# A change to a kernel

A Trainium2 kernel in raw Bass. Each change is traced through the code before it is run; then its result is given, and at the end why.

## The inputs

From the reference program:

~~~python
kernel_name = 'mk_rec_standalone_d1_rec_r8_b161b8'
~~~

The reference program's inputs, by name, type and shape:

~~~text
r_goby_idx: int32 [2048]
r_is_indel: int32 [2048]
r_matches_ref: int32 [2048]
r_from_seq: int32 [2048, 64]
r_to_seq: int32 [2048, 64]
r_count_fwd: int32 [2048]
r_count_rev: int32 [2048]
r_nwf_numbers: int32 [11, 2048, 32]
r_nwf_freqs: int32 [11, 2048, 32]
L0_rec_goby_emb: float32 [100, 4]
L0_rec_bool_emb: float32 [2, 2]
L0_rec_count_emb: float32 [12500, 5]
L0_rec_base_emb: float32 [85, 6]
L0_rec_seq_Wx: float32 [6, 256]
L0_rec_seq_Wh: float32 [64, 256]
L0_rec_seq_b: float32 [256]
L0_rec_nwf_num_emb: float32 [6, 1000, 4]
L0_rec_nwf_freq_emb: float32 [6, 1000, 4]
L0_rec_nwf_Wx: float32 [6, 8, 32]
L0_rec_nwf_Wh: float32 [6, 8, 32]
L0_rec_nwf_b: float32 [6, 32]
L0_rec_reduce_W: float32 [234, 64]
L0_rec_reduce_b: float32 [64]
~~~

## The kernel

This version passes the check below. Parts that the changes do not touch are left out, as marked.

~~~python
from contextlib import ExitStack
import numpy as np
import concourse.bass as bass
from concourse import mybir
F32 = mybir.dt.float32
BF16 = mybir.dt.bfloat16
I32 = mybir.dt.int32
I16 = mybir.dt.int16
ALU = mybir.AluOpType
ACT = mybir.ActivationFunctionType
P = 128
B = 2048
SLOTS = B // P
LANES = P
SEQ_T, NWF_T = 64, 32
SEQ_H, SEQ_E, VOCAB = 64, 6, 85
NWF_H, NWF_E, NWF_ROWS = 8, 8, 1000
FEATURES = 11
SETS = [(0, 2), (2, 2), (4, 2), (6, 2), (8, 1), (9, 2)]
NSETS = len(SETS)
OUT = 64
GATES = [(0, ACT.Sigmoid), (2, ACT.Tanh), (1, ACT.Sigmoid), (3, ACT.Sigmoid)]
CH = 512
CELLS = [("seq", 0, 0), ("seq", 0, 1), ("seq", 0, 2), ("nwf", None, 0), ("seq", 0, 3), ("seq", 1, 0),
         ("seq", 1, 1), ("nwf", None, 1), ("seq", 1, 2), ("seq", 1, 3), ("nwf", None, 2)]
NC = len(CELLS)
SEQ_SLOTS = [k for k, x in enumerate(CELLS) if x[0] == "seq"]
NWF_SLOTS = [k for k, x in enumerate(CELLS) if x[0] == "nwf"]
NWF_CELLS = [(0, 512), (512, 512), (1024, 384)]
UNITS = []
for _m, (_f, _n) in enumerate(SETS):
    for _ty in range(2):
        for _q in ([(0, 1), (2, 3)] if _n == 2 else [(0, 1, 2, 3)]):
            UNITS.append((_ty, _m, _q))
NU = len(UNITS)
SEQ_UNITS = [(0, 0), (0, 1), (1, 0), (1, 1)]
NS = len(SEQ_UNITS)
SEQ_UNIT_SLOTS = [CELLS.index(("seq", p, 2 * c + 1)) for p, c in SEQ_UNITS]
STORED_AS = [FEATURES * ty + 2 * m - (m == 5) + (q[0] // 2) for ty, m, q in UNITS]
SET_END = [max(u for u, x in enumerate(UNITS) if x[1] == m) for m in range(NSETS)]
# ... lines 41 to 46 stand in the diff
        self.i, self.times, self.plus = i, times, plus
    def count(self, each, more, per=1):
        if self.i is None:
            return (each * self.plus + more) // per
        return self.i * (self.times * each // per) + (each * self.plus + more) // per
    @property
    def parity(self):
        return self.plus % 2
    @property
    def slots(self):
        if self.i is None and self.plus == 0:
            return SEQ_SLOTS
        if self.i is None and self.plus == NWF_T:
            return NWF_SLOTS
        return list(range(NC))
    @property
    def lookups(self):
        return self.i is not None or self.plus < NWF_T
    @property
    def seq_lookups(self):
        return self.i is not None or self.plus < SEQ_T // 2 - 1
def at_least(eng, sem, value):
    if isinstance(value, int) and value <= 0:
        return
    eng.wait_ge(sem, value)
def unit_of(r, u):
    return (NU * r.plus + u) % RING
def build(nc, goby_idx, is_indel, matches_ref, from_seq, to_seq, count_fwd, count_rev, numbers, freqs,
          goby_emb, bool_emb, count_emb, base_emb, seq_Wx, seq_Wh, seq_b, num_emb, freq_emb,
          nwf_Wx, nwf_Wh, nwf_b, reduce_W, reduce_b, consts, out):
    ctx = ExitStack()
    with ctx:
        def sb(name, shape, dt, stack=ctx):
            return stack.enter_context(nc.sbuf_tensor(name, shape, dt))
        def sem(name):
            return ctx.enter_context(nc.semaphore(name))
# ... lines 83 to 88 stand in the diff
        nwf_hx_all = sb("nwf_hx", [P, 2, 2, FEATURES * LANES], F32)
# ... lines 90 to 108 stand in the diff
        seq_onehot_used = sem("seq_onehot_used")
        seq_x_done = sem("seq_x_done")
        def seqs(r, q, more=0):
            return r.count(NS, q + 1 + more + NS)
        def load_tokens(sp, r, q, seq_step):
            par, c = SEQ_UNITS[q]
            at_least(sp, seq_onehot_ready, 2 * seqs(r, q, -2))
            sp.dma_start(tok[:, q % 2, :],
                         tok_dram[bass.ds(seq_step + par, 1), 4 * c:4 * c + 4, :, :, :]
                         .rearrange("t h z o l -> t (h z o l)")
                         .to_broadcast([P, 4 * CH])).then_inc(tokens_here[q % 2], 16)
        def seq_compare(dve, r, q):
            at_least(dve, tokens_here[q % 2], r.count(16 * NS, 16 * (q - q % 2 + 2 + NS), 2))
            for n in range(2):
                at_least(dve, seq_onehot_used, 2 * seqs(r, q, -1) + n - 1)
                nc.vector.tensor_scalar(seq_onehot[:, n, :], tok[:, q % 2, :],
                                        cst[:, C_SEQ + n:C_SEQ + n + 1], None,
                                        ALU.is_equal).then_inc(seq_onehot_ready, 1)
        def seq_products(pe, r, q):
            at_least(pe, seq_x_done, seqs(r, q, -1))
            for part in range(2):
                at_least(pe, seq_onehot_ready, 2 * seqs(r, q, -1) + part + 1)
                view = seq_onehot[:, part, :].rearrange("p (c h z l) -> p c h z l", c=2, h=2, z=2)
                for z, row in ((0, 64), (1, 0)):
                    for i in range(2):
                        last = nc.tensor.matmul(sx_ps[row + 32 * i:row + 32 * i + 32, :], seq_tab[:, part, :],
                                                view[:, i, :, z, :], start=(part == 0), stop=(part == 1))
                last.then_inc(seq_onehot_used, 1)
        def store_seq_x(act, r, q):
            par, pair = SEQ_UNITS[q]
            at_least(act, seq_onehot_used, 2 * seqs(r, q))
            for z, row in ((0, 64), (1, 0)):
                for i in range(2):
                    at = (2 * pair + i) * CH
# ... lines 143 to 152 stand in the diff
        wrap = sb("wrap", [P, nidx], I16, prep)
        dig = [sb(f"dig{k}", [P, nidx], BF16, prep) for k in range(2)]
        turned = [sb(f"turned{k}", [P, nidx], BF16, prep) for k in range(2)]
        ident_bf = sb("ident_bf", [P, P], BF16, prep)
        tab_f = sb("tab_f", [P, 2 * NSETS + 2, 32], F32, prep)
        tab_r = sb("tab_r", [P, 2 * NSETS + 2, 32], F32, prep)
        tab_p = sb("tab_p", [P, 3, 2 * NSETS + 2, 32], BF16, prep)
        base_p = sb("base_p", [P, 2, 32], F32, prep)
        few_in = sb("few_in", [P, 5, SLOTS], I32, prep)
        few_f = sb("few_f", [P, 5, SLOTS], F32, prep)
        tp = [prep.enter_context(nc.psum_tensor(f"tp{n}", [P, 4, LANES], BF16)) for n in range(4)]
# ... lines 164 to 171 left out
        s_out_w = sem("s_out_w")
# ... lines 173 to 175 left out
        s_digits = sem("s_digits")
        s_turned = sem("s_turned")
        s_evicted = sem("s_evicted")
        s_stored = [sem(f"s_stored{k}") for k in range(2)]
        s_chain = sem("s_chain")
        PASSES = [(0, "seq"), (1, "seq"), (2, "low"), (2, "high"), (3, "low"), (3, "high")]
        GROUPS = [2] * 2 + [FEATURES] * 4
        STORES = [2] * 2 + [4] * 4
        groups_before = [sum(GROUPS[:n]) for n in range(len(PASSES) + 1)]
        def stores_before(n):
            return sum(STORES[m] for m in range(n) if m % 2 == n % 2)
        def turned_at(n, grp):
            flat = turned[n % 2][:, :]
            if n < 2:
                return flat[:, grp * CH:(grp + 1) * CH].rearrange("p (q l) -> p q l", q=4)
            if grp == 8:
# ... lines 192 to 197 stand in the diff
            for row, rows, w in ((hrow, SEQ_H, seq_Wh), (xrow, SEQ_E, seq_Wx), (xrow + SEQ_E, 1, seq_b[None, :])):
                weight_dmas.append((seq_w[row:row + rows, z, :, :].rearrange("p g u -> p (g u)"), w))
        for s in range(8):
            for base, w in ((0, nwf_Wh), (64, nwf_Wx)):
                weight_dmas.append((nwf_rows[base + 8 * s:base + 8 * s + 8, :, :].rearrange(
                    "p (m g) u -> p m (g u)", m=NSETS), w.rearrange("m d c -> d m c")))
        for ty, src in enumerate((num_emb, freq_emb)):
            for m in range(NSETS):
                t = tab_f[:, 2 * m + ty, :].rearrange("p (a d) -> p a d", d=4)
                table_dmas.append((t[:, 0:7, :], src[m, 0:7 * P, :].rearrange("(a b) d -> b a d", b=P)))
                table_dmas.append((t[0:NWF_ROWS - 7 * P, 7, :], src[m, 7 * P:NWF_ROWS, :]))
        cut = P - VOCAB
        for dst, src in ((tab_f[0:VOCAB, 2 * NSETS, 0:SEQ_E], base_emb),
                         (tab_f[VOCAB:P, 2 * NSETS, 0:SEQ_E], base_emb[0:cut, :]),
# ... lines 212 to 226 stand in the diff
                at, width = ((0, 4), (4, 2), (6, 2), (8, 5), (13, 5))[n]
                nc.gpsimd.indirect_dma_start(
# ... lines 229 to 236 stand in the diff
                for n, src in enumerate((goby_idx, is_indel, matches_ref, count_fwd, count_rev)):
                    sp.dma_start(few_in[:, n, :], src.rearrange("(b s) -> b s", s=SLOTS)).then_inc(s_few, 16)
                for k, src in enumerate((from_seq, to_seq)):
                    sp.dma_start(seq_in[k], src.rearrange("(b s) t -> b (s t)", s=SLOTS)).then_inc(s_in[k], 16)
                sp.dma_start(cst[:, :], consts).then_inc(s_cst, 16)
# ... lines 242 to 287 stand in the diff
                pool.wait_ge(s_small_set, 1)
                nc.gpsimd.memset(small_rows[:, :, 18:19], 1.0).then_inc(s_small_set, 1)
                for p in range(2):
                    for z in range(2):
                        last = nc.gpsimd.memset(seq_hx[p][z][:, :], 0.0)
                last.then_inc(s_state, 1)
                nc.gpsimd.memset(nwf_c[:, :], 0.0)
# ... lines 295 to 300 stand in the diff
                def link(ins):
                    chain[0] += 1
# ... lines 303 to 308 stand in the diff
                    link(nc.vector.tensor_scalar(wrap, near, 0.0, float(rows), ALU.is_lt, ALU.mult))
                    link(nc.vector.tensor_tensor(near, near, wrap, ALU.add))
                dve.wait_ge(s_few, 16 * 5)
                for n, rows in enumerate((100, 2, 2, 12500, 12500)):
                    in_range(few_f[:, n, :], few_idx[:, n, :], few_in[:, n, :], rows)
# ... lines 314 to 316 left out
                for n, (k, kind) in enumerate(PASSES):
                    w = SLOTS * SEQ_T if k < 2 else nidx
                    if kind != "high":
                        dve.wait_ge(s_in[k], 16)
                        in_range(near[:, 0:w], wrap[:, 0:w], seq_in[k] if k < 2 else nwf_in[k - 2],
                                 VOCAB if k < 2 else NWF_ROWS)
                    if n >= 2:
                        dve.wait_ge(s_turned, groups_before[n - 1])
                    digit = near
                    if kind != "seq":
                        link(nc.vector.tensor_scalar(wrap[:, 0:w], near[:, 0:w], 127 if kind == "low" else 896, None,
                                                     ALU.bitwise_and))
# ... lines 329 to 337 stand in the diff
                for part in range(3):
                    link(nc.vector.tensor_copy(tab_p[:, part, :, :], left[:, :, :]))
                    if part < 2:
                        link(nc.vector.tensor_tensor(rest[:, :, :], left[:, :, :], tab_p[:, part, :, :], ALU.subtract))
                    left, rest = rest, left
                nc.vector.tensor_copy(tab[:, :, :, :], tab_p[:, :, 0:2 * NSETS, :])
                for n in range(2):
                    one, other = tab_p[:, n, 2 * NSETS + n, :], tab_p[:, n + 1, 2 * NSETS + n, :]
                    link(nc.vector.tensor_scalar(base_p[:, n, :], one, cst[:, C_FIRST + 2 * n:C_FIRST + 2 * n + 1],
                                                 None, ALU.mult))
                    nc.vector.scalar_tensor_tensor(out=seq_tab[:, n, :], in0=other,
# ... lines 349 to 355 stand in the diff
                for n in range(len(PASSES)):
                    pe.wait_ge(s_digits, n + 1)
                    for grp in range(GROUPS[n]):
                        at = groups_before[n] + grp
                        if at >= 4:
                            pe.wait_ge(s_evicted, at - 3)
                        for q in range(4):
                            block_at = (4 * grp + q) * P
                            last = nc.tensor.transpose(tp[at % 4][:, q, :], dig[n % 2][:, block_at:block_at + P],
# ... lines 365 to 371 stand in the diff
        low = sb("low", [P, RING, 4 * CH], BF16, work)
        high = sb("high", [P, RING, CH], BF16, work)
        onehot = sb("onehot", [P, RING, 4 * CH], BF16, work)
        kept = sb("kept", [P, RING, CH], F32, work)
        gates = [[sb(f"gate{g}{p}", [P, CH], F32, work) for p in range(2)] for g in range(4)]
        ig = sb("ig", [P, 2, CH], F32, work)
        tanh_c = sb("tanh_c", [P, 2, CH], F32, work)
        g_ps = [work.enter_context(nc.psum_tensor(f"g_ps{g}", [P, CH], F32)) for g in range(4)]
        e_ps = [work.enter_context(nc.psum_tensor(f"e_ps{n}", [P, CH], F32)) for n in range(2)]
        x_ps = work.enter_context(nc.psum_tensor("x_ps", [P, CH], F32))
        low_here = [sem(f"low_here{n}") for n in range(2)]
        high_here = [sem(f"high_here{n}") for n in range(2)]
        onehot_ready = sem("onehot_ready")
        looked_up = sem("looked_up")
# ... lines 386 to 393 stand in the diff
        c_scaled = sem("c_scaled")
        c_ready = sem("c_ready")
# ... lines 396 to 401 stand in the diff
        y_summed = sem("y_summed")
        y_ready = sem("y_ready")
        y_stored = sem("y_stored")
        def cell_number(r, k, more=0, each=1, plus=0):
            if r.i is not None:
                return r.count(each * NC, each * (k + 1 - len(NWF_SLOTS) + more) + plus)
            if k not in r.slots:
                return 0
            earlier = NC * r.plus - len(NWF_SLOTS) if r.plus else 0
            return each * (earlier + r.slots.index(k) + 1 + more) + plus
# ... lines 412 to 417 left out
        def before(r):
            return Round(r.i, r.times, r.plus - 1)
        def has_before(r):
            return r.i is not None or r.plus > 0
        def cell_cols(cell):
            kind, _, c = cell
            return (c * CH, CH) if kind == "seq" else NWF_CELLS[c]
        def cell_sets(c):
            return [m for m, (f, n) in enumerate(SETS) if NWF_CELLS[c][0] <= f * LANES < sum(NWF_CELLS[c])]
# ... lines 427 to 440 stand in the diff
                at_least(sp, onehot_ready, units(r, 2 * k + 1, -RING))
                sp.dma_start(low[:, at:at + 2, :],
                             low_dram[bass.ds(step, 1), both, :, :].rearrange("t u r c -> t u (r c)")
                             .to_broadcast([P, 2, 4 * CH])).then_inc(low_here[pair], 16)
                at_least(sp, kept_ready, units(r, 2 * k + 1, -RING))
                for g in range(4):
                    sp.dma_start(high[32 * g:32 * g + 32, at:at + 2, :],
                                 high_dram[bass.ds(step, 1), both, g, :]
                                 .to_broadcast([32, 2, CH])).then_inc(high_here[pair], 16)
# ... lines 450 to 454 left out
        def keep_wanted(dve, r, u):
            at = unit_of(r, u)
# ... lines 457 to 462 left out
        def new_h(k, r):
            kind, par, c = CELLS[k]
            at, n = cell_cols(CELLS[k])
# ... lines 466 to 468 left out
        def new_h_low(pool, r, k, slot2):
            _, n = cell_cols(CELLS[k])
            at_least(pool, tanh_ready, cell_number(r, k))
            nc.gpsimd.tensor_tensor(new_h(k, r)[0], gates[3][slot2][0:64, 0:n], tanh_c[0:64, slot2, 0:n],
                                    ALU.mult).then_inc(h_low, 1)
        def new_h_high(dve, r, k, slot2):
            _, n = cell_cols(CELLS[k])
            at_least(dve, tanh_ready, cell_number(r, k))
            nc.vector.tensor_tensor(new_h(k, r)[1], gates[3][slot2][64:128, 0:n], tanh_c[64:128, slot2, 0:n],
                                    ALU.mult).then_inc(h_high, 1)
        def c_of(k):
            at, n = cell_cols(CELLS[k])
            return (seq_c if CELLS[k][0] == "seq" else nwf_c)[:, at:at + n], n
        def parity2(r, k):
            return (NC * r.plus - len(NWF_SLOTS) + k) % 2 if r.i is not None else (cell_number(r, k) - 1) % 2
        def cell_before(r, k):
            n = r.slots.index(k)
            if not n and r.i is None and r.plus == 0:
                return None
            prev, slot = (r, r.slots[n - 1]) if n else (before(r), before(r).slots[-1])
# ... lines 489 to 494 stand in the diff
                    keep_wanted(dve, r, 2 * k - 2)
                    keep_wanted(dve, r, 2 * k - 1)
                if k == 0 and has_before(r):
                    keep_wanted(dve, before(r), NU - 2)
                    keep_wanted(dve, before(r), NU - 1)
                if r.lookups:
                    for u in (2 * k, 2 * k + 1):
                        at = unit_of(r, u)
                        at_least(dve, low_here[at // 2], pair_fills(r, k, 16))
                        at_least(dve, looked_up, units(r, u, -RING))
                        nc.vector.tensor_scalar(onehot[:, at, :], low[:, at, :], cst[:, C_LOW:C_LOW + 1], None,
                                                ALU.is_equal).then_inc(onehot_ready, 1)
                if k in r.slots:
# ... lines 508 to 513 left out
                    at_least(dve, c_scaled, cell_number(r, k))
                    at_least(dve, ig_ready, cell_number(r, k))
                    nc.vector.tensor_tensor(c, c, ig[:, two, 0:n], ALU.add).then_inc(c_ready, 1)
        def round_gpsimd(pool, r):
            for k in range(NC):
                if k in r.slots:
                    two = parity2(r, k)
                    _, n = cell_cols(CELLS[k])
                    at_least(pool, gate_done, gate_number(r, k, 1))
                    at_least(pool, c_ready, cell_number(r, k, -2))
                    nc.gpsimd.tensor_tensor(ig[:, two, 0:n], gates[0][two][:, 0:n], gates[1][two][:, 0:n],
# ... lines 525 to 534 stand in the diff
            nc.scalar.activation(tanh_c[:, slot2, 0:n], c, ACT.Tanh).then_inc(tanh_ready, 1)
        def store_x(act, r, m):
            f, count = SETS[m]
            at, n = f * LANES, count * LANES
            at_least(act, kept_used, units(r, SET_END[m]))
            hx = nwf_hx[r.parity]
            nc.scalar.copy(hx[0][64:128, at:at + n], x_ps[64:128, 0:n])
            nc.scalar.copy(hx[1][0:64, at:at + n], x_ps[0:64, 0:n]).then_inc(nwf_x_done, 1)
        def round_scalar(act, r):
            for k in range(NC):
                kind, par, c = CELLS[k]
                if k in r.slots:
                    two = parity2(r, k)
                    at_least(act, h_low, cell_number(r, k, -2))
                    at_least(act, h_high, cell_number(r, k, -2))
                    at, n = cell_cols(CELLS[k])
                    for g, (place, func) in enumerate(GATES):
                        at_least(act, gate_ready, gate_number(r, k, g))
                        if kind == "seq":
                            last = nc.scalar.activation(gates[g][two][:, :], g_ps[g][:, :], func)
                        else:
                            for m in cell_sets(c):
                                a, w = SETS[m][0] * LANES - at, SETS[m][1] * LANES
                                last = nc.scalar.activation(gates[g][two][:, a:a + w], g_ps[g][:, a:a + w], func,
                                                            bias=nwf_bias[:, m, place:place + 1])
# ... lines 560 to 565 stand in the diff
                    if r.lookups and SET_SLOT[m] == k:
                        store_x(act, r, m)
                    if has_before(r) and SET_SLOT[m] - NC == k:
                        store_x(act, before(r), m)
        def round_tensor(pe, r):
            for k in range(NC):
                kind, par, c = CELLS[k]
                at, n = cell_cols(CELLS[k])
                if k in r.slots:
                    if kind == "seq":
                        back, slot = previous_seq(k)
                        prev = before(r) if back else r
                        at_least(pe, h_low, cell_number(prev, slot))
                        at_least(pe, h_high, cell_number(prev, slot))
                        at_least(pe, seq_x_done, seqs(before(r), SEQ_UNITS.index((par, c // 2))))
                    else:
                        at_least(pe, h_low, cell_number(before(r), k))
                        at_least(pe, h_high, cell_number(before(r), k))
# ... lines 584 to 591 stand in the diff
                                                        seq_hx[par][z][:, at:at + n], start=True, stop=True)
                        else:
                            for m in cell_sets(c):
                                a, w = SETS[m][0] * LANES, SETS[m][1] * LANES
                                for z in range(2):
                                    last = nc.tensor.matmul(g_ps[g][64 * z:64 * z + 64, a - at:a - at + w],
                                                            nwf_w[:, z, m, place, :],
# ... lines 599 to 604 stand in the diff
                                [(before(r), NU - 2), (before(r), NU - 1)] if not k and has_before(r) else []):
                    bring(pe, prev, u)
                if r.lookups:
                    for u in (2 * k, 2 * k + 1):
                        ty, m, _ = UNITS[u]
                        slot = unit_of(r, u)
                        at_least(pe, onehot_ready, units(r, u))
                        at_least(pe, kept_ready, units(r, u, -2))
                        for part in range(3):
                            for g in range(4):
                                last = nc.tensor.matmul(e_ps[u % 2][32 * g:32 * g + 32, :], tab[:, part, 2 * m + ty, :],
                                                        onehot[:, slot, g * CH:(g + 1) * CH],
                                                        start=(part == 0), stop=(part == 2))
                        last.then_inc(looked_up, 1)
        def bring(pe, r, u):
            ty, m, quads = UNITS[u]
            n = SETS[m][1] * LANES
            at_least(pe, kept_ready, units(r, u))
            if ty == 0 and quads[0] == 0:
                at_least(pe, nwf_x_done, sets(r, m, -1))
            for i, q in enumerate(quads):
                last = nc.tensor.matmul(x_ps[QUAD_AT[q]:QUAD_AT[q] + 32, 0:n],
# ... lines 627 to 658 stand in the diff
        with nc.Block() as block:
            @block.sync
            def _(sp):
                for r in HEAD:
                    round_sync(sp, r, r.plus, 2 * r.plus + 2)
                with sp.Fori(0, PAIRS) as i:
                    for h in range(2, 4):
# ... lines 666 to 671 stand in the diff
                                 y[:, 8 * z:8 * z + 8, :]).then_inc(y_stored, 16)
                sp.wait_ge(y_stored, 32)
            @block.vector
            def _(dve):
                for z in range(2):
                    for part in range(2):
                        src = slice(64 * part, 64 * part + 64)
                        row = 64 * (part ^ z)
                        last = nc.vector.tensor_tensor(
# ... lines 681 to 684 left out
                last.then_inc(nwf_w_ready, 1)
                for r in HEAD:
                    round_vector(dve, r)
                with dve.Fori(0, PAIRS) as i:
                    for h in range(2, 4):
                        round_vector(dve, Round(i, 2, h))
                for r in TAIL:
                    round_vector(dve, r)
                new_h_high(dve, TAIL[-1], NC - 1, parity2(TAIL[-1], NC - 1))
                for z in range(2):
                    dve.wait_ge(y_summed, z + 1)
                    nc.vector.tensor_scalar(y[:, 8 * z:8 * z + 8, :].rearrange("b s o -> b (s o)"), e_ps[z][:, :],
# ... lines 697 to 716 stand in the diff
                for r in HEAD:
                    round_scalar(act, r)
                with act.Fori(0, PAIRS) as i:
                    for h in range(2, 4):
                        round_scalar(act, Round(i, 2, h))
                for r in TAIL[:-1]:
                    round_scalar(act, r)
                act.wait_ge(small_turned, 1)
                nc.scalar.copy(small[:, :], sx_ps[:, :]).then_inc(small_ready, 1)
                round_scalar(act, TAIL[-1])
                tanh_of(act, TAIL[-1], NC - 1, parity2(TAIL[-1], NC - 1))
            @block.tensor
            def _(pe):
# ... lines 730 to 736 left out
                pe.wait_ge(s_gather, 16 * len(SMALL))
                rows = small_rows[:, :, :].rearrange("b s d -> b (s d)")
                for q in range(4):
                    last = nc.tensor.transpose(sx_ps[:, q * LANES:(q + 1) * LANES], rows[:, q * P:(q + 1) * P],
                                               cst[:, C_ID:C_ID + P])
                last.then_inc(small_turned, 1)
# ... lines 743 to 757 left out
    for n, rows in enumerate((part[0], part[2])):
# ... lines 759 to 767 left out
def kernel(**inputs):
# ... lines 769 to 772 left out
    for name in _INS:
        a = np.ascontiguousarray(inputs[name])
        arrays[f"in_{name}"] = a
        args.append(nc.dram_tensor(f"in_{name}", a.shape, mybir.dt.from_np(a.dtype), kind="ExternalInput").ap())
    c = constants()
    arrays["in_consts"] = c
    args.append(nc.dram_tensor("in_consts", c.shape, F32, kind="ExternalInput").ap())
    args.append(nc.dram_tensor("out_y", (B, OUT), F32, kind="ExternalOutput").ap())
# ... lines 781 to 783 left out
~~~

## The check

Each version is built for the chip and then run in the instruction-level simulator with its race detector on. The run must end, and the outputs must be finite and agree with the reference within bounds. A version can fail by a data race, a semaphore race, a deadlock, NaN or inf, wrong values, a read of memory that it has not written, or a refusal by the build. The simulator fills memory that was never written with NaN and refuses most reads of bytes that still belong to an earlier tile.

## Change 1, to the kernel above

~~~diff
--- before.py
+++ after.py
@@ -41,6 +41,8 @@
 SET_SLOT = [e // 2 + 1 for e in SET_END]
 QUAD_AT = [64, 96, 0, 32]
 RING = 4
+SMALL_DIMS = 19
+REST = FEATURES * NWF_H + SMALL_DIMS
 C_ID, C_RED, C_DIAG, C_LOW, C_HIGH, C_SEQ, C_FIRST, C_ALL = 0, 128, 192, 256, 257, 258, 260, 264
 class Round:
     def __init__(self, i, times, plus):
@@ -83,6 +85,7 @@
         low_dram = nc.dram_tensor("low_digits", [NWF_T, NU, 4, CH], BF16, kind="Internal").ap()
         high_dram = nc.dram_tensor("high_digits", [NWF_T, NU, 4, CH], BF16, kind="Internal").ap()
         tok_dram = nc.dram_tensor("seq_tokens", [SEQ_T, SLOTS // 2, 2, 2, LANES], BF16, kind="Internal").ap()
+        h_dram = nc.dram_tensor("last_h", [SLOTS, NWF_H, FEATURES * LANES], F32, kind="Internal").ap()
         cst = sb("cst", [P, C_ALL], F32)
         seq_hx = [[sb(f"seq_hx{p}{z}", [P, B], F32) for z in range(2)] for p in range(2)]
         seq_c = sb("seq_c", [P, B], F32)
@@ -90,19 +93,21 @@
         nwf_hx = [[nwf_hx_all[:, p, z, :] for z in range(2)] for p in range(2)]
         nwf_c = sb("nwf_c", [P, FEATURES * LANES], F32)
         seq_w = sb("seq_w", [P, 2, 4, SEQ_H], F32)
-        nwf_out_w = sb("nwf_out_w", [P, FEATURES, 8, OUT], F32)
         seq_out_w = sb("seq_out_w", [P, 2, OUT], F32)
         nwf_w = sb("nwf_w", [P, 2, NSETS, 4, 64], F32)
         nwf_bias = sb("nwf_bias", [P, NSETS, 4], F32)
         tab = sb("tab", [P, 3, 2 * NSETS, 32], BF16)
         seq_tab = sb("seq_tab", [P, 2, 32], BF16)
+        rest_w = sb("rest_w", [REST, OUT], F32)
         small_rows = sb("small_rows", [P, SLOTS, 32], F32)
         few_idx = sb("few_idx", [P, 5, SLOTS], I32)
         nwf_rows = sb("nwf_rows", [P, NSETS * 4, 8], F32)
         tok = sb("tok", [P, 2, 4 * CH], BF16)
         seq_onehot = sb("seq_onehot", [P, 2, 4 * CH], BF16)
-        small = sb("small", [P, 4 * LANES], F32)
-        y = sb("y", [P, SLOTS, OUT], F32)
+        index_space = sb("index_space", [P, FEATURES * SLOTS * NWF_T], I32)
+        small = index_space[:, 0:4 * LANES].bitcast(F32)
+        y = index_space[:, 4 * LANES:4 * LANES + SLOTS * OUT].bitcast(F32).rearrange("b (s o) -> b s o", s=SLOTS)
+        rest = index_space[0:REST, 2 * SLOTS * OUT:2 * SLOTS * OUT + B].bitcast(F32).rearrange("k (s b) -> k s b", s=SLOTS)
         sx_ps = ctx.enter_context(nc.psum_tensor("sx_ps", [P, CH], F32))
         tokens_here = [sem(f"tokens_here{n}") for n in range(2)]
         seq_onehot_ready = sem("seq_onehot_ready")
@@ -143,10 +148,9 @@
                     last = nc.scalar.copy(seq_hx[par][z][row:row + 32, at:at + CH],
                                           sx_ps[row + 32 * i:row + 32 * i + 32, :])
             last.then_inc(seq_x_done, 1)
-        small_w = sb("small_w", [P, 4, OUT], F32)
         prep = ExitStack()
         nidx = FEATURES * SLOTS * NWF_T
-        nwf_in = [nwf_out_w[:, :, :, :].rearrange("p j s o -> p (j s o)").bitcast(I32),
+        nwf_in = [index_space[:, :],
                   nwf_hx_all[:, :, :, :].rearrange("p a z c -> p (a z c)").bitcast(I32)]
         seq_in = [seq_c[:, k * SLOTS * SEQ_T:(k + 1) * SLOTS * SEQ_T].bitcast(I32) for k in range(2)]
         near = sb("near", [P, nidx], I16, prep)
@@ -192,6 +196,20 @@
                 return flat[:, 8 * CH:9 * CH].rearrange("p (q l) -> p q l", q=4)
             at, i = ((grp // 2) * 2 * CH, grp % 2) if grp < 8 else (9 * CH, grp - 9)
             return flat[:, at:at + 2 * CH].rearrange("p (q i l) -> p q i l", q=4, i=2)[:, :, i, :]
+        def store_pass(sp, n):
+            k, kind = PASSES[n]
+            half = turned[n % 2]
+            sp.wait_ge(s_evicted, groups_before[n + 1])
+            if kind == "seq":
+                for odd in range(2):
+                    sp.dma_start(tok_dram[:, :, k, odd, :], half[64 * odd:64 * odd + 64, 0:8 * LANES]
+                                 .rearrange("p (h l) -> p h l", h=8)).then_inc(s_stored[n % 2], 16)
+            else:
+                dram = low_dram if kind == "low" else high_dram
+                for r in range(4):
+                    sp.dma_start(dram[:, FEATURES * (k - 2):FEATURES * (k - 1), r, :],
+                                 half[32 * r:32 * r + 32, :].rearrange("p (u c) -> p u c", c=CH)
+                                 ).then_inc(s_stored[n % 2], 16)
         weight_dmas, table_dmas, out_dmas = [], [], []
         for z in range(2):
             hrow, xrow = (0, 64) if z == 0 else (64, 0)
@@ -212,15 +230,11 @@
                          (tab_f[0:VOCAB - cut, 2 * NSETS + 1, 0:SEQ_E], base_emb[cut:VOCAB, :]),
                          (tab_f[VOCAB - cut:2 * VOCAB - cut, 2 * NSETS + 1, 0:SEQ_E], base_emb)):
             table_dmas.append((dst, src))
-        for r in range(4):
-            out_dmas.append((small_w[32 * r:32 * r + 8, r, :], reduce_W[0:8, :]))
-            out_dmas.append((small_w[32 * r + 8:32 * r + 18, r, :], reduce_W[136:146, :]))
-            out_dmas.append((small_w[32 * r + 18:32 * r + 19, r, :], reduce_b[None, :]))
+        for at, src in ((0, reduce_W[146:234, :]), (88, reduce_W[0:8, :]), (96, reduce_W[136:146, :]),
+                        (106, reduce_b[None, :])):
+            out_dmas.append((rest_w[at:at + src.shape[0], :], src))
         for z in range(2):
             out_dmas.append((seq_out_w[64 * z:64 * z + 64, z, :], reduce_W[8 + 64 * z:72 + 64 * z, :]))
-        for s in range(SLOTS):
-            out_dmas.append((nwf_out_w[8 * s:8 * s + 8, :, s % 8, :],
-                             reduce_W[146:234, :].rearrange("(j u) o -> u j o", u=NWF_H)))
         def gather_small(pool, places):
             for n, s in places:
                 table = (goby_emb, bool_emb, bool_emb, count_emb, count_emb)[n]
@@ -229,8 +243,9 @@
                     out=small_rows[:, s, at:at + width], out_offset=None, in_=table,
                     in_offset=bass.IndirectOffsetOnAxis(ap=few_idx[:, n, s:s + 1], axis=0)).then_inc(s_gather, 16)
         SMALL = [(n, s) for n in range(5) for s in range(SLOTS)]
-        EARLY = 40
-        LATE = 4
+        EARLY = 30
+        LATE = 3
+        EARLY_SEQ = 2
         with nc.Block() as block:
             @block.sync
             def _(sp):
@@ -242,46 +257,44 @@
                 for k, src in enumerate((numbers, freqs)):
                     sp.dma_start(nwf_in[k].rearrange("p (j c) -> p j c", j=FEATURES),
                                  src.rearrange("j (b s) t -> b j (s t)", s=SLOTS)).then_inc(s_in[2 + k], 16)
+                for n in range(2):
+                    store_pass(sp, n)
                 sp.wait_ge(s_zero, 1)
                 for dst, src in table_dmas:
                     sp.dma_start(dst, src).then_inc(s_tables, 16)
+                store_pass(sp, 2)
                 for dst, src in weight_dmas:
                     sp.dma_start(dst, src).then_inc(s_weights, 16)
+                store_pass(sp, 3)
+                for k in range(2):
+                    sp.wait_ge(s_stored[k], 16 * STORES[k])
+                for q in range(EARLY_SEQ):
+                    load_tokens(sp, Round(None, 0, -1), q, 0)
                 for s in range(SLOTS):
                     sp.dma_start(nwf_bias[8 * s:8 * s + 8, :, :], nwf_b.rearrange("m (g u) -> u m g", g=4),
                                  allow_slow_non_contiguous=True).then_inc(s_weights, 16)
-                for k in range(2):
-                    sp.wait_ge(s_stored[k], 16 * STORES[k])
-                for q in range(NS):
+                for dst, src in out_dmas:
+                    sp.dma_start(dst, src).then_inc(s_out_w, 16)
+                for n in range(4, len(PASSES)):
+                    store_pass(sp, n)
+                for q in range(EARLY_SEQ, NS):
                     load_tokens(sp, Round(None, 0, -1), q, 0)
                 sp.wait_ge(s_weights, 16 * (len(weight_dmas) + SLOTS))
+                sp.wait_ge(s_out_w, 16 * len(out_dmas))
+                for k in range(2):
+                    sp.wait_ge(s_stored[k], 16 * stores_before(len(PASSES) + k))
             @block.scalar
             def _(act):
                 for n, (k, kind) in enumerate(PASSES):
-                    half = turned[n % 2]
                     if n >= 2:
                         act.wait_ge(s_stored[n % 2], 16 * stores_before(n))
                     for grp in range(GROUPS[n]):
                         at = groups_before[n] + grp
                         act.wait_ge(s_turned, at + 1)
                         nc.scalar.copy(turned_at(n, grp), tp[at % 4][:, :, :]).then_inc(s_evicted, 1)
-                    act.wait_ge(s_evicted, groups_before[n + 1])
-                    if kind != "seq":
-                        dram = low_dram if kind == "low" else high_dram
-                        for r in range(4):
-                            act.dma_start(dram[:, FEATURES * (k - 2):FEATURES * (k - 1), r, :],
-                                          half[32 * r:32 * r + 32, :].rearrange("p (u c) -> p u c", c=CH)
-                                          ).then_inc(s_stored[n % 2], 16)
-                    else:
-                        for odd in range(2):
-                            act.dma_start(tok_dram[:, :, k, odd, :],
-                                          half[64 * odd:64 * odd + 64, 0:8 * LANES]
-                                          .rearrange("p (h l) -> p h l", h=8)).then_inc(s_stored[n % 2], 16)
                 act.wait_ge(s_state, 1)
-                for q in range(NS):
+                for q in range(EARLY_SEQ):
                     store_seq_x(act, Round(None, 0, -1), q)
-                for k in range(2):
-                    act.wait_ge(s_stored[k], 16 * stores_before(len(PASSES) + k))
             @block.gpsimd
             def _(pool):
                 nc.gpsimd.memset(small_rows[:, :, :], 0.0).then_inc(s_small_set, 1)
@@ -295,6 +308,9 @@
                 pool.wait_ge(s_small_set, 2)
                 pool.wait_ge(s_few_idx, 1)
                 gather_small(pool, SMALL[:EARLY])
+                pool.wait_ge(s_digits, 5)
+                nc.gpsimd.memset(seq_c[:, :], 0.0)
+                nc.gpsimd.memset(nwf_hx_all[:, 0, :, :], 0.0)
             @block.vector
             def _(dve):
                 chain = [0]
@@ -303,6 +319,7 @@
                     ins.then_inc(s_chain, 1)
                     dve.wait_ge(s_chain, chain[0])
                 nc.vector.memset(tab_f[:, :, :], 0.0)
+                nc.vector.memset(seq_out_w[:, :, :], 0.0)
                 nc.vector.memset(seq_w[:, :, :, :], 0.0).then_inc(s_zero, 1)
                 def in_range(near, wrap, src, rows):
                     link(nc.vector.tensor_scalar(near, src, float(-rows), float(rows - 1), ALU.max, ALU.min))
@@ -329,9 +346,6 @@
                         digit = wrap
                     nc.vector.tensor_copy(dig[n % 2][:, 0:w], digit[:, 0:w]).then_inc(s_digits, 1)
                     dve.wait_ge(s_digits, n + 1)
-                nc.vector.memset(seq_c[:, :], 0.0)
-                for z in range(2):
-                    nc.vector.memset(nwf_hx[0][z][:, :], 0.0)
                 dve.wait_ge(s_tables, 16 * len(table_dmas))
                 link(nc.vector.memset(tab_f[:, 2 * NSETS:, SEQ_E:SEQ_E + 1], 1.0))
                 left, rest = tab_f, tab_r
@@ -349,7 +363,7 @@
                                                    scalar=cst[:, C_FIRST + 2 * n + 1:C_FIRST + 2 * n + 2],
                                                    in1=base_p[:, n, :], op0=ALU.mult,
                                                    op1=ALU.add).then_inc(s_seq_tab, 1)
-                for q in range(NS):
+                for q in range(EARLY_SEQ):
                     seq_compare(dve, Round(None, 0, -1), q)
             @block.tensor
             def _(pe):
@@ -365,7 +379,7 @@
                                                        ident_bf[:, :])
                         last.then_inc(s_turned, 1)
                 pe.wait_ge(s_seq_tab, 2)
-                for q in range(NS):
+                for q in range(EARLY_SEQ):
                     seq_products(pe, Round(None, 0, -1), q)
         prep.close()
         work = ExitStack()
@@ -386,8 +400,6 @@
         kept_ready = sem("kept_ready")
         kept_used = sem("kept_used")
         nwf_x_done = sem("nwf_x_done")
-        out_zero = sem("out_zero")
-        x_cleared = sem("x_cleared")
         gate_ready = sem("gate_ready")
         gate_done = sem("gate_done")
         ig_ready = sem("ig_ready")
@@ -396,6 +408,8 @@
         tanh_ready = sem("tanh_ready")
         h_low = sem("h_low")
         h_high = sem("h_high")
+        h_in_dram = [sem(f"h_in_dram{c}") for c in range(3)]
+        rest_here = sem("rest_here")
         nwf_w_ready = sem("nwf_w_ready")
         small_turned = sem("small_turned")
         small_ready = sem("small_ready")
@@ -427,14 +441,12 @@
         def previous_seq(k):
             _, p, c = CELLS[k]
             return (1 - p, next(n for n, x in enumerate(CELLS) if x == ("seq", 1 - p, c)))
+        def late_seq_unit(r, k):
+            return EARLY_SEQ + k if r.i is None and r.plus == 0 and EARLY_SEQ + k < NS else None
         def round_sync(sp, r, step, seq_step):
             for k in range(NC):
                 if k in SEQ_UNIT_SLOTS and r.seq_lookups:
                     load_tokens(sp, r, SEQ_UNIT_SLOTS.index(k), seq_step)
-                if r.i is None and r.plus == NWF_T - 2:
-                    sp.wait_ge(out_zero, 2 + FEATURES)
-                    for dst, src in out_dmas[k::NC]:
-                        sp.dma_start(dst, src).then_inc(s_out_w, 16)
                 at, pair = unit_of(r, 2 * k), pair_slot(r, k)
                 one, other = STORED_AS[2 * k], STORED_AS[2 * k + 1]
                 both = slice(one, other + 1, other - one)
@@ -489,6 +501,8 @@
             return prev, slot, parity2(prev, slot)
         def round_vector(dve, r):
             for k in range(NC):
+                if late_seq_unit(r, k):
+                    seq_compare(dve, before(r), late_seq_unit(r, k))
                 if k in SEQ_UNIT_SLOTS and r.seq_lookups:
                     seq_compare(dve, r, SEQ_UNIT_SLOTS.index(k))
                 if k > 0 and r.lookups:
@@ -525,10 +539,9 @@
                                             ALU.mult).then_inc(ig_ready, 1)
                     if cell_before(r, k):
                         new_h_low(pool, *cell_before(r, k))
-                if r.i is None and r.plus == 0:
-                    gather_small(pool, SMALL[EARLY + LATE * k:EARLY + LATE * (k + 1)])
-                if r.i is None and r.plus == 1:
-                    nc.gpsimd.memset(nwf_out_w[:, k, :, :], 0.0).then_inc(out_zero, 1)
+                if r.i is None and r.plus < 2:
+                    at = EARLY + LATE * (NC * r.plus + k)
+                    gather_small(pool, SMALL[at:at + LATE])
         def tanh_of(act, r, k, slot2):
             c, n = c_of(k)
             at_least(act, c_ready, cell_number(r, k))
@@ -560,6 +573,8 @@
                         last.then_inc(gate_done, 1)
                     if cell_before(r, k):
                         tanh_of(act, *cell_before(r, k))
+                if late_seq_unit(r, k):
+                    store_seq_x(act, before(r), late_seq_unit(r, k))
                 if k in SEQ_UNIT_SLOTS and r.seq_lookups:
                     store_seq_x(act, r, SEQ_UNIT_SLOTS.index(k))
                 for m in range(NSETS):
@@ -584,8 +599,8 @@
                         at_least(pe, nwf_x_done, sets(before(r), cell_sets(c)[-1]))
                         if r.i is None and r.plus == 1 and c == 0:
                             pe.wait_ge(nwf_w_ready, 1)
+                    at_least(pe, gate_done, cell_number(r, k, -1, 4))
                     for g, (place, _) in enumerate(GATES):
-                        at_least(pe, gate_done, cell_number(r, k, -2, 4, g + 1))
                         if kind == "seq":
                             for z in range(2):
                                 last = nc.tensor.matmul(g_ps[g][64 * z:64 * z + 64, :], seq_w[:, z, place, :],
@@ -599,6 +614,8 @@
                                                             nwf_hx[1 - r.parity][z][:, a:a + w],
                                                             start=True, stop=True)
                         last.then_inc(gate_ready, 1)
+                if late_seq_unit(r, k):
+                    seq_products(pe, before(r), late_seq_unit(r, k))
                 if k in SEQ_UNIT_SLOTS and r.seq_lookups:
                     seq_products(pe, r, SEQ_UNIT_SLOTS.index(k))
                 for prev, u in ([(r, 2 * k - 2), (r, 2 * k - 1)] if k and r.lookups else
@@ -627,32 +644,39 @@
                                         cst[:, C_RED + 32 * ty:C_RED + 32 * ty + 32],
                                         kept[:, unit_of(r, u), i * n:(i + 1) * n], start=(ty == 0), stop=(ty == 1))
             last.then_inc(kept_used, 1)
+        def regroup(sp):
+            sp.wait_ge(small_ready, 1)
+            for s in range(4):
+                sp.dma_start(rest[FEATURES * NWF_H:REST, s::4, :],
+                             small[32 * s:32 * s + SMALL_DIMS, :].rearrange("d (q b) -> d q b", q=4)
+                             ).then_inc(rest_here, 16)
+            for c, (at, n) in enumerate(NWF_CELLS):
+                for done in (h_low, h_high):
+                    sp.wait_ge(done, cell_number(TAIL[-1], NWF_SLOTS[c]))
+                for z in range(2):
+                    sp.dma_start(h_dram[8 * z:8 * z + 8, :, at:at + n].rearrange("s u c -> (s u) c"),
+                                 nwf_hx[0][z][64 * z:64 * z + 64, at:at + n]).then_inc(h_in_dram[c], 16)
+            for c, (at, n) in enumerate(NWF_CELLS):
+                sp.wait_ge(h_in_dram[c], 32)
+                for j in range(at // LANES, (at + n) // LANES):
+                    sp.dma_start(rest[NWF_H * j:NWF_H * j + NWF_H, :, :],
+                                 h_dram[:, :, j * LANES:(j + 1) * LANES].rearrange("s u b -> u s b")
+                                 ).then_inc(rest_here, 16)
         def dense(pe):
             y_ps = [e_ps[z][:, :].rearrange("b (s o) -> b s o", s=8) for z in range(2)]
-            pe.wait_ge(small_ready, 1)
-            pe.wait_ge(s_out_w, 16 * len(out_dmas))
-            final = Round(None, 0, SEQ_T // 2 - 1)
             for done in (h_low, h_high):
-                pe.wait_ge(done, cell_number(final, SEQ_SLOTS[-1]))
+                pe.wait_ge(done, cell_number(TAIL[-2], SEQ_SLOTS[-1]))
             for s in range(SLOTS):
-                rows = slice(s * LANES, (s + 1) * LANES)
-                into = y_ps[s // 8][:, s % 8, :]
-                nc.tensor.matmul(into, small[:, (s // 4) * LANES:(s // 4 + 1) * LANES], small_w[:, s % 4, :],
-                                 start=(s % 8 == 0), stop=False, skip_group_check=True)
                 for half in range(2):
-                    nc.tensor.matmul(into, seq_hx[0][half][:, rows], seq_out_w[:, half, :],
-                                     start=False, stop=False, skip_group_check=True)
-            pe.wait_ge(x_cleared, 1)
-            for c, (at, n) in enumerate(NWF_CELLS):
-                for done in (h_low, h_high):
-                    pe.wait_ge(done, cell_number(Round(None, 0, NWF_T), NWF_SLOTS[c]))
-                for z in range(2):
-                    for j in range(at // LANES, (at + n) // LANES):
-                        last = nc.tensor.matmul(e_ps[z][:, :], nwf_hx[0][z][:, j * LANES:(j + 1) * LANES],
-                                                nwf_out_w[:, j, :, :].rearrange("p s o -> p (s o)"),
-                                                start=False, stop=(j == FEATURES - 1), skip_group_check=True)
-                    if c == len(NWF_CELLS) - 1:
-                        last.then_inc(y_summed, 1)
+                    nc.tensor.matmul(y_ps[s // 8][:, s % 8, :], seq_hx[0][half][:, s * LANES:(s + 1) * LANES],
+                                     seq_out_w[:, half, :], start=(half == 0 and s % 8 == 0), stop=False,
+                                     skip_group_check=True)
+            pe.wait_ge(rest_here, 16 * (4 + FEATURES))
+            for s in range(SLOTS):
+                last = nc.tensor.matmul(y_ps[s // 8][:, s % 8, :], rest[:, s, :], rest_w[:, :],
+                                        start=False, stop=(s % 8 == 7), skip_group_check=True)
+                if s % 8 == 7:
+                    last.then_inc(y_summed, 1)
         PAIRS = (NWF_T - 4) // 2
         HEAD = [Round(None, 0, n) for n in range(2)]
         TAIL = [Round(None, 0, n) for n in range(NWF_T - 2, NWF_T + 1)]
@@ -666,6 +690,7 @@
                         round_sync(sp, Round(i, 2, h), i * 2 + h, i * 4 + (2 * h + 2))
                 for r in TAIL[:-1]:
                     round_sync(sp, r, r.plus, 2 * r.plus + 2)
+                regroup(sp)
                 for z in range(2):
                     sp.wait_ge(y_ready, z + 1)
                     sp.dma_start(out.rearrange("(b s) o -> b s o", s=SLOTS)[:, 8 * z:8 * z + 8, :],
@@ -697,20 +722,13 @@
                                             0.0, None, ALU.max).then_inc(y_ready, 1)
             @block.gpsimd
             def _(pool):
-                nc.gpsimd.memset(small_w[:, :, :], 0.0).then_inc(out_zero, 1)
-                nc.gpsimd.memset(seq_out_w[:, :, :], 0.0).then_inc(out_zero, 1)
                 for r in HEAD:
                     round_gpsimd(pool, r)
                 with pool.Fori(0, PAIRS) as i:
                     for h in range(2, 4):
                         round_gpsimd(pool, Round(i, 2, h))
-                for r in TAIL[:-1]:
+                for r in TAIL:
                     round_gpsimd(pool, r)
-                pool.wait_ge(h_high, cell_number(TAIL[-2], NWF_SLOTS[-1]))
-                nc.gpsimd.memset(nwf_hx[0][1][0:64, :], 0.0)
-                nc.gpsimd.memset(nwf_hx[0][0][64:128, :], 0.0).then_inc(x_cleared, 1)
-                pool.wait_ge(x_cleared, 1)
-                round_gpsimd(pool, TAIL[-1])
                 new_h_low(pool, TAIL[-1], NC - 1, parity2(TAIL[-1], NC - 1))
             @block.scalar
             def _(act):
~~~

### Trace

**Step 1. Hunks in order.**
- Constants: `SMALL_DIMS = 19`, `REST = 88 + 19 = 107`.
- New DRAM `last_h` [16, 8, 1408].
- `nwf_out_w`, `small_w` and the separate `small`, `y` go. `rest_w` [107, 64] and `index_space` [128, 5632] I32 arrive, with views `small`, `y`, `rest`.
- `nwf_in[0]` is `index_space`.
- `store_pass` moves the digit stores from the scalar queue to sync.
- `out_dmas` becomes 4 + 2 DMAs, issued in prep.
- `EARLY` 30, `LATE` 3, `EARLY_SEQ` 2.
- The memsets of `seq_c` and `nwf_hx_all[:, 0]` move to GpSimd; `seq_out_w` is zeroed on Vector.
- Seq units 2 and 3 move to round 0, slots 0 and 1, on three engines.
- Semaphores: out `out_zero`, `x_cleared`; in `h_in_dram[3]`, `rest_here`.
- The `gate_done` wait is hoisted. `regroup` is new and the body of `dense` is rewritten. The GpSimd tail is simplified.

**Step 2. Space and views.** `index_space` is 22528 bytes per partition, exactly the old `nwf_out_w` (11·8·64·4). The separate `small` (2048), `y` (4096) and `small_w` (1024) vanish and 256 bytes of `rest_w` are added, so space shrinks. Columns: `small` 0..512, `y` 512..1536, `rest` 2048..4096 of 5632. They are disjoint. The index data in the same bytes is last read by Vector in pass 2 of the prep block, before the main block starts.

Does the name `rest` clash with `left, rest = tab_f, tab_r`? That assignment is local to the vector function; `regroup` and `dense` see the view.

**Step 3. Does the sync queue deadlock in prep?** `groups_before` = 0, 2, 4, 15, 26, 37, 48. Sync waits `s_evicted` 2 and 4, then `s_zero` (Vector's first memsets), issues the tables, waits 15, issues weights, waits 26. Scalar pass 2 waits `s_stored[0]` 32, given by `store_pass(sp, 0)`; pass 3 needs `s_stored[1]` 32 from store 1; pass 4 needs 16·6 = 96, from store 2; pass 5 needs 96 from store 3. Each is issued before sync blocks on the pass that needs it. Vector's table wait comes after its passes and needs no later store. There is no cycle.

**Step 4. Shared `s_stored`.** Can pass 2's increments satisfy a wait meant for pass 0? The Trainium skill's DMA page warns that DMAs in flight sharing one semaphore can fill each other's count. Here store 2 is issued only after `s_evicted` 15, and those evictions follow Scalar's wait for 32. Store 0 has fully landed by then. The same holds for pairs 1/3, 2/4 and 3/5. Sync's 32 wait before the token loads is therefore sound. The final waits are 16·10 on both semaphores.

**Step 5. Moved memsets.** `seq_c` holds `seq_in`, `nwf_hx_all` holds `nwf_in[1]`. The last reader is `in_range` of pass 4 (`(3, "low")`), each op linked by `s_chain`, followed by the fifth `s_digits` increment. `pool.wait_ge(s_digits, 5)` is exactly past it; pass 5 reads only `near`. Gathers ahead on that queue do not depend on anything GpSimd does later.

**Step 6. Weights.** Rows 0..88, 88..96, 96..106 and 106 sum to 107, with no hole. `seq_out_w` is zeroed before the `seq_w` memset that increments `s_zero`, on one in-order Vector queue, as `tab_f` is; its DMAs follow sync's wait. All six are waited by `s_out_w` 96 before the block ends, which replaces the wait removed from `dense`.

**Step 7. Deferred seq units, waits in numbers.** For Round −1, `seqs` is q+1+more. Token loads for 2 and 3 wait `seq_onehot_ready` 2 and 4, both reached in prep by compares 0 and 1; their loads are issued after the last digit stores, and those depend on neither. Round 0:
- Vector slot 0 compares unit 2 (tokens 32, `seq_onehot_used` 3 and 4, both from prep).
- Tensor slot 0: gates (needs `seq_x_done` 1), then products 2 (`seq_x_done` 2).
- Scalar slot 0 stores unit 2 at used 6.
- Vector slot 1 compares unit 3 at used 5 and 6, then round-0 unit 0 at used 7 and 8.
- Tensor slot 1: gates (`gate_done` 4), products 3 (`seq_x_done` 3), products of unit 0 (`seq_x_done` 4).
- Scalar slot 1 stores unit 3 at used 8, then unit 0 at 10.

Could Vector at slot 1 block the slot-1 gates? Those gates need only Scalar's four slot-0 activations, so used 7 arrives. `SEQ_UNIT_SLOTS` is [1, 4, 6, 9], so the order of units is unchanged. The first reader of units 2 and 3 is slot 5, which waits `seq_x_done` 3, and slot 8 waits 4. Unit 2's store writes the x partitions of `seq_hx[1]`, while h goes to the other 64.

`late_seq_unit` gives 2 and 3, both truthy, and None elsewhere; HEAD[1] and the tail have other `plus`.

**Step 8. Gate wait.** Old: 4(N−2)+g+1. New: 4(N−1), which equals the old wait at g = 3. It is stronger for g = 0..2 and depends only on Scalar's cell N−1, whose gates never need cell N. Bank protection holds.

**Step 9. Gathers.** 30 + 3·22 = 96 covers all 80; surplus slices are empty. The `s_gather` total stays 16·80.

**Step 10. `regroup`.** `small` puts slot 4q+s at partitions 32s; the destination `rest[88:107, s::4, :]` selects slots s, s+4, … in q order. Dims 0..7, 8..17 and 18 meet `W[0:8]`, `W[136:146]` and the bias. For h: z=0 sits in partitions 0..63, z=1 in 64..127 (x is in the others by `store_x`), row 8s+u, so `h_dram[8z:8z+8]` is right. `"s u b -> u s b"` puts feature j at rows 8j..8j+8, matching `reduce_W[146:234]`. Is the final h complete? The waits are `h_low` and `h_high` at 350, 351, 352; the last comes from the trailing `new_h_low`/`new_h_high`. Parity 0 is what the old `dense` read.

The DRAM round trip has two writes per c on their own semaphore, waited at 32 before the reads. DMA never touches PSUM here.

The removed `x_cleared` wait goes with its memsets: only h partitions are copied, so x remnants need no clearing.

**Step 11. `dense`.** It waits for round 31 slot 9, the last writer of `seq_hx[0]`. Start is set at s = 0 and s = 8 only, one clear per bank; by the PSUM page of the Trainium skill, later columns find clear bits and overwrite, and half 1 and the rest product add. The rest matmul is K=107, M=128, N=64 from partition 0, legal. `rest_here` 240 = 16·15 covers 4 + 11 DMAs, filling all 107×2048 elements. `y_summed` fires at s = 7 and 15, after which that bank is untouched. Earlier readers of `e_ps` finish before `bring`'s `kept_ready` wait in the last round. The lines calling `dense` are left out; its place after that round is not visible.

**Step 12. Weighing.** No fault found. The riskiest new access is Tensor reading `rest`, filled through `last_h`; `sp.wait_ge(h_in_dram[c], 32)` and `pe.wait_ge(rest_here, 16 * (4 + FEATURES))` close it. Remaining doubt lies in builder acceptance of `s::4` on a bitcast view and in unseen lines. The forecast is a pass.

Verdict before the run: it passes the check (chance of passing: 87 in 100).

### Result

The version passed the check.

## Why change 1 passed

A near version failed with a semaphore race:

~~~text
SemaphoreRace: SP (I-1799) waits for semaphore $143 h_in_dram >= 32, which can be met by SP (I-1788) (incremented it to 16), SP (I-1789) (incremented it to 32) and also by SP (I-1796) (incremented it to 80), SP (I-1797) (incremented it to 96): on hardware the wait may pass after either.
~~~

From that version to this one:

~~~diff
--- before.py
+++ after.py
@@ -409,5 +409,5 @@
         h_low = sem("h_low")
         h_high = sem("h_high")
-        h_in_dram = sem("h_in_dram")
+        h_in_dram = [sem(f"h_in_dram{c}") for c in range(3)]
         rest_here = sem("rest_here")
         nwf_w_ready = sem("nwf_w_ready")
@@ -656,7 +656,7 @@
                 for z in range(2):
                     sp.dma_start(h_dram[8 * z:8 * z + 8, :, at:at + n].rearrange("s u c -> (s u) c"),
-                                 nwf_hx[0][z][64 * z:64 * z + 64, at:at + n]).then_inc(h_in_dram, 16)
+                                 nwf_hx[0][z][64 * z:64 * z + 64, at:at + n]).then_inc(h_in_dram[c], 16)
             for c, (at, n) in enumerate(NWF_CELLS):
-                sp.wait_ge(h_in_dram, 32 * (c + 1))
+                sp.wait_ge(h_in_dram[c], 32)
                 for j in range(at // LANES, (at + n) // LANES):
                     sp.dma_start(rest[NWF_H * j:NWF_H * j + NWF_H, :, :],
~~~

The result is a pass; the place most easily broken is the DRAM round trip in `regroup`. Sync issues six stores into `h_dram`, two per entry of `NWF_CELLS`. Nothing makes one pair land before the next is issued, since the waits between pairs are on `h_low` and `h_high` only. Each group of reads into `rest` needs its own pair complete.

`.then_inc(h_in_dram[c], 16)` with `sp.wait_ge(h_in_dram[c], 32)` gives each pair its own semaphore. 2·16 = 32 is its whole count, so no other store can meet that wait.

The near version put all six stores on one `h_in_dram` and waited `32 * (c + 1)`. Its message says the wait for 32 (I-1799) can be met by I-1788 and I-1789, and also by I-1796 and I-1797, counted to 80 and 96. Those last are likely the third pair, the fifth and sixth stores (80 = 5·16, 96 = 6·16).

The deciding rule stands in the message. The Trainium skill's DMA page agrees: completion is not FIFO, and DMAs in flight that share a semaphore can fill each other's count. So the near version could read `h_dram` before the first pair landed. A chip run of either version: not run.

The trace in hindsight. The forecast was right. Step 10 decided it: two writes per `c` "on their own semaphore, waited at 32 before the reads". Step 4 applied the same rule to `s_stored`, where the eviction chain orders the stores.

Recounted: `s_stored` 96 and 160, `seq_x_done` 3 and 4, cells 350 to 352, `rest_here` 240, gathers 96 for 80.

Step 11 rests on left-out lines for the place of the `dense` call and for the readers of `e_ps` in `keep_wanted`. The pass settles, for build and simulator, the doubt of step 12 about `s::4` on a bitcast view and those unseen lines; it settles nothing about a chip.

To carry over. When a change sends several DMA groups through DRAM and reads each group back, check that each group's wait can be met only once that group's stores have landed, for example by one semaphore per group in flight, or by a wait for the earlier group before the next is issued.
